# A change to a kernel

A Trainium2 kernel in Tile. Each change is traced through the code before it is run; then its result is given, and at the end why.

## The inputs

From the reference program:

~~~python
kernel_name = 'mk_prb_d2_jaxref_r4_e6f30c'
~~~

The reference program's inputs, by name, type and shape:

~~~text
L0_attn_x: float32 [8, 512, 256]
L0_attn_Wq: float32 [256, 1024]
L0_attn_bq: float32 [1024]
L0_attn_Wk: float32 [256, 1024]
L0_attn_bk: float32 [1024]
L0_attn_Wv: float32 [256, 1024]
L0_attn_bv: float32 [1024]
L0_attn_Wo: float32 [1024, 256]
L0_attn_bo: float32 [256]
L0_ffn_weight_int8: int8 [256, 256]
L0_ffn_weight_scale: float32 [256, 1]
L0_ffn_bias: float32 [256]
L1_attn_compare_left: float32 [256, 64]
L1_attn_compare_right: float32 [256, 64]
L1_attn_threshold: float32 [1]
L1_attn_gate_bias: float32 [1]
L1_ffn_W_r: float32 [256, 256]
L1_ffn_W_k: float32 [256, 256]
L1_ffn_W_v: float32 [256, 256]
L1_ffn_mu_r: float32 [256]
L1_ffn_mu_k: float32 [256]
~~~

## The kernel

This version passes the check below.

~~~python
from contextlib import ExitStack
import concourse.bass as bass
import concourse.tile as tile
from concourse import mybir
from concourse.masks import make_causal_mask, make_identity
from concourse._compat import with_exitstack
F32 = mybir.dt.float32
BF16 = mybir.dt.bfloat16
I8 = mybir.dt.int8
AF = mybir.ActivationFunctionType
ALU = mybir.AluOpType
AX = mybir.AxisListType
PSUM = bass.MemoryType.PSUM
P = 128
B, S, D = 8, 512, 256
H, L = 16, 64
NT = S // P
NK = D // P
NG = H // 4
NP = H // 2
KC = 64
WARM = 13
LN_EPS = 1e-5
Q_EPS = 1e-5
MASKED = -8e9
BIG = 3.0e38
Q = 32
NH = NP // 4
UNITS = ((15,), (14, 0), (13, 1), (12, 2), (11, 3), (10, 4), (9, 5), (8, 6), (7,))
RUNS = (UNITS[0:2], UNITS[2:4], UNITS[4:6], UNITS[6:8], UNITS[8:9])
PLACE = {i: n for n, i in enumerate(i for us in UNITS for i in us)}
BIAS = 2 * S
TURNS = BIAS + 3 * NP
ROUND = 12582912.0
@with_exitstack
def two_layers(
    ctx: ExitStack, tc, x, turns, Wq, Wk, Wv, Wo, w8, rows, sides, second, gates, out,
):
    nc = tc.nc
    const = ctx.enter_context(tc.tile_pool(name="const", bufs=1))
    big = ctx.enter_context(tc.tile_pool(name="big", bufs=2))
    small = ctx.enter_context(tc.tile_pool(name="small", bufs=8))
    xpool = ctx.enter_context(tc.tile_pool(name="xpool", bufs=1))
    far = ctx.enter_context(tc.tile_pool(name="far", bufs=1, space=bass.MemoryType.DRAM))
    ps = ctx.enter_context(tc.tile_pool(name="ps", bufs=8, space=PSUM))
    def bank(name):
        return ps.tile([P, S], F32, tag="b", name=name)
    def whole(name, columns=S):
        t = big.tile([P, NK * (S + 1)], F32, tag="big", name=name)
        return t[:, : NK * columns].rearrange("p (k n) -> p k n", k=NK)
    def tokens(b):
        return x[b].rearrange("(t p) c -> p t c", p=P)
    def output_tile(name):
        return xpool.tile([P, NT, D], F32, tag="x1", name=name, bufs=3)
    x1_far = [far.tile([P, NT * D], F32, name=f"x1f_{b}") for b in range(B - 1)]
    xn_far = [far.tile([P, 4, NK * S // 4], F32, name=f"xnf_{b}") for b in range(B)]
    def load_x(b, parts=1):
        t = xpool.tile([P, NT, D], F32, tag="x", name=f"x_{b}")
        for h in range(parts):
            rows = slice(h * NT // parts, (h + 1) * NT // parts)
            nc.sync.dma_start(t[:, rows, :], tokens(b)[:, rows, :])
        return t
    cs = const.tile([P, TURNS], F32, name="cs")
    wqkv = [const.tile([P, NG, NK, 4 * L], F32, name=f"w{n}") for n in "qkv"]
    def load_group(which, g, n=1):
        nc.sync.dma_start(wqkv[which][:, g : g + n], (Wq, Wk, Wv)[which][:, g : g + n])
    x_next = [load_x(0, 2)]
    load_group(0, 0)
    load_group(1, 0)
    nc.sync.dma_start(cs, turns)
    load_group(0, 1)
    load_group(1, 1)
    load_group(2, 0, 2)
    load_group(1, 2, 2)
    ident = const.tile([P, P], F32, name="ident")
    make_identity(nc, ident)
    warm = bank("warm")
    for _ in range(WARM):
        nc.tensor.matmul(warm[:, :P], ident, ident, start=True, stop=True)
    cmask = const.tile([P, S], F32, name="cmask")
    nc.gpsimd.memset(cmask, 0.0)
    for j in range(4):
        own = cmask[j * Q : j * Q + Q, S - Q :]
        nc.gpsimd.affine_select(
            out=own, in_=own, compare_op=ALU.is_ge, fill=MASKED, base=0,
            pattern=[[-1, Q]], channel_multiplier=1,
        )
    mhalf = const.tile([P, NT], F32, name="mhalf")
    nc.gpsimd.memset(mhalf, -0.5)
    crl = const.tile([P, NK, 2 * KC], F32, name="crl")
    w2 = wqkv[1].rearrange("p g k n -> p (g k n)")[:, : 3 * NK * D].rearrange(
        "p (j k n) -> p j k n", j=3, k=NK
    )
    gs = const.tile([P, 2 * NK + 2], F32, name="gs")
    nmus = const.tile([P, 2 * NK], F32, name="nmus")
    tg = gs[:, 2 * NK :]
    w8b = const.tile([P, NK, D], BF16, name="w8b")
    rw = const.tile([P, 3, D], F32, name="rw")
    bob = rw[:, 1, :]
    xs = const.tile([P, 2], F32, name="xs")
    def load_second():
        nc.scalar.dma_start(crl, sides.rearrange("(k p) n -> p k n", p=P))
        nc.scalar.dma_start(gs, gates)
    def spread_second():
        nc.vector.tensor_scalar(crl[:, :, :KC], crl[:, :, :KC], 1.0 / D**0.5, None, ALU.mult)
        nc.vector.tensor_scalar(nmus, gs[:, : 2 * NK], -1.0, 1.0, ALU.mult, ALU.add)
    def statistics(src, name, parts=1, power=True):
        st = small.tile([P, NT, 6], F32, tag="st", name=f"st_{name}", bufs=2)
        mv = small.tile([P, NT, 2], F32, tag="mv", name=f"mv_{name}", bufs=2)
        ve = small.tile([P, NT], F32, tag="ve", name=f"ve_{name}", bufs=2)
        rstd = small.tile([P, NT], F32, tag="rstd", name=f"rstd_{name}", bufs=2)
        for h in range(parts):
            rows = slice(h * NT // parts, (h + 1) * NT // parts)
            for t in range(NT)[rows]:
                nc.vector.bn_stats(st[:, t, :], src[:, t, :])
            for t in range(NT)[rows]:
                nc.vector.bn_aggr(mv[:, t, :], st[:, t, :])
            if power:
                nc.vector.tensor_scalar(ve[:, rows], mv[:, rows, 1], LN_EPS, None, ALU.add)
                nc.gpsimd.tensor_tensor(rstd[:, rows], ve[:, rows], mhalf[:, rows], ALU.pow)
        if power:
            return mv, rstd
        def later():
            nc.vector.tensor_scalar(ve, mv[:, :, 1], LN_EPS, None, ALU.add)
            nc.gpsimd.tensor_tensor(rstd, ve, mhalf, ALU.pow)
            return mv, rstd
        return later
    def normalise(src, dst, stats, engine=None):
        mv, rstd = stats
        for t in range(NT):
            (engine or nc.vector).tensor_scalar(
                dst[:, t, :], src[:, t, :], mv[:, t, 0:1], rstd[:, t : t + 1],
                ALU.subtract, ALU.mult,
            )
    x1s = {}
    def fetch_output(b, dst):
        x1s[b] = dst
        nc.sync.dma_start(dst.rearrange("p t n -> p (t n)"), x1_far[b])
    def fetch_input(b, r):
        r_ = r.rearrange("p (a n) -> p a n", a=4)
        for m in range(4):
            nc.sync.dma_start(r_[bass.ts(m, Q)], xn_far[b][:, m].rearrange("(a k) n -> k a n", a=4))
        return r
    def round_input(r):
        nc.gpsimd.tensor_scalar(r, r, xs[:, 1:2], ROUND, ALU.mult, ALU.add)
    def clip(r, xq):
        nc.vector.tensor_scalar(
            xq.rearrange("p (n a r) -> p n a r", a=4, r=Q), r.rearrange("p (a n r) -> p n a r", a=4, r=Q),
            -ROUND, -128.0, ALU.add, ALU.max,
        )
        nc.vector.tensor_scalar(xq, xq, 127.0, 127.0, ALU.min, ALU.min)
    def add_quantised(b, half, xq, u):
        rows = slice(2 * half, 2 * half + 2)
        acc = bank(f"acc_{b}_{half}").rearrange("p (j n) -> p j n", j=2)
        xq_ = xq.rearrange("p (k n) -> p k n", k=NK)
        for j in range(2):
            for k in range(NK):
                nc.tensor.matmul(
                    acc[:, j, :], xq_[:, k, bass.ts(2 * half + j, P)], w8b[:, k, :],
                    start=(k == 0), stop=(k == NK - 1),
                )
        u = u.rearrange("p (j n) -> p j n", j=2)
        for j in range(2):
            nc.vector.scalar_tensor_tensor(
                u[:, j, :], acc[:, j, :], xs[:, 0:1], rw[:, 0, :], ALU.mult, ALU.mult
            )
        nc.gpsimd.tensor_tensor(x1s[b][:, rows, :], x1s[b][:, rows, :], u, ALU.add)
    xns, xts, mixed, lr, pcs, sums = {}, {}, {}, {}, {}, {}
    def norm(b, dst):
        xns[b] = dst
        stats = statistics(x1s[b], f"b{b}")
        return lambda: normalise(x1s[b], dst, stats)
    def turn_input(b, dst):
        nc.vector.memset(dst[:, :, 0:1], 0.0)
        for k in range(NK):
            pb = bank(f"pyt_{b}_{k}")
            for t in range(NT):
                nc.tensor.transpose(
                    pb[:, bass.ts(t, P)], xns[b][:, t, bass.ts(k, P)], ident
                )
            nc.scalar.copy(dst[:, k, 1:], pb)
        xts[b] = dst
    def sides_of(b, one, two):
        pb = bank(f"plr_{b}")
        for k in range(NK):
            nc.tensor.matmul(
                pb, crl[:, k, :], xts[b][:, k, 1:], start=(k == 0), stop=(k == NK - 1)
            )
        nc.scalar.copy(one, pb)
        nc.sync.dma_start(two[:KC, :], one[KC:, :])
        nc.sync.dma_start(two[KC:, :], one[:KC, :])
        lr[b] = one, two
    first_sides = wqkv[0].rearrange("p g k n -> p (g k n)")[:, : 2 * S].rearrange(
        "p (t s) -> p t s", t=2
    )
    with ExitStack() as c0:
        c0.enter_context(tc.manual_schedule())
        def pool(name, bufs, **kw):
            return c0.enter_context(tc.tile_pool(name=name, bufs=bufs, **kw))
        work = pool("work", 1)
        qk = pool("qk", 4)
        prob = pool("prob", 4)
        attp = pool("att", 4)
        away = pool("away", 2, space=bass.MemoryType.DRAM)
        def line(name):
            return work.tile([P, S], F32, tag="w", name=name, bufs=2)
        wo = work.tile([P, NP, D], F32, name="wo")
        rest = {}
        def load_rest():
            rest[0] = work.tile([P, NK, D // 4], mybir.dt.int32, tag="xq", name="w8i")
            for dst, src in (
                (wo, Wo.rearrange("(c p) n -> p c n", p=P)),
                (rest[0], w8.rearrange("(k p) n -> p k n", p=P)),
                (rw, rows.to_broadcast([P, 3 * D]).rearrange("p (r n) -> p r n", r=3)),
            ):
                nc.scalar.dma_start(dst, src)
        def spread_rest():
            nc.vector.tensor_copy(w8b, rest.pop(0).bitcast(I8))
        xnT = {}
        amax = work.tile([P, B], F32, name="amax")
        normed, seen = {}, {}
        def look_at(b, power=True):
            xt = x_next.pop(0)
            seen[b] = xt, statistics(xt, f"a{b}", parts=2 if b == 0 else 1, power=power)
        def norm_input(b, engine=None):
            xt, stats = seen.pop(b)
            normalise(xt, xt, stats() if callable(stats) else stats, engine)
            normed[b] = xt
        def greatest_of(b):
            nc.vector.tensor_reduce(
                amax[:, b : b + 1], normed[b], AX.XY, ALU.max, apply_absolute_value=True
            )
        def prepare(b):
            norm_input(b)
            greatest_of(b)
        def turned_input(b):
            t = big.tile([P, NK * (S + 1)], F32, tag="big", name=f"xnT_{b}")[:, : NK * S]
            xnT[b] = t.rearrange("p (a k n) -> p k a n", a=4, k=NK)
            return t
        def turn_x(b):
            xn = normed.pop(b)
            t = work.tile([P, 4, NK, NT, Q], F32, tag="xnl", name=f"xs_{b}")
            for k in range(NK):
                nc.vector.transpose(
                    t[:, :, k].rearrange("p m t r -> p t m r"),
                    xn[:, :, bass.ts(k, P)].rearrange("p t (m q) -> p t m q", m=4),
                )
            nc.sync.dma_start(
                xn_far[b], t.rearrange("p m k t r -> p m (k t r)")
            )
            fetch_input(b, turned_input(b))
        def keep_input(b):
            flat = kept.pop(b).rearrange("p (a n) -> p a n", a=4)
            for m in range(4):
                nc.sync.dma_start(
                    xn_far[b][:, m].rearrange("(a k) n -> k a n", a=4), flat[bass.ts(m, Q)]
                )
        kept = {}
        def transpose_x(b):
            xn = normed.pop(b)
            kept[b] = turned_input(b)
            for k in range(NK):
                pb = bank(f"pxt_{b}_{k}")
                for t in range(NT):
                    nc.tensor.transpose(
                        pb[:, bass.ts(t, P)], xn[:, t, bass.ts(k, P)], ident
                    )
                nc.scalar.copy(
                    xnT[b][:, k].rearrange("p a (t r) -> p t a r", r=Q),
                    pb.rearrange("p (t a r) -> p t a r", a=4, r=Q),
                )
            if b > 0:
                keep_input(b)
        spread = {}
        def greatest():
            m = small.tile([P, 1], F32, tag="m", name="m", bufs=1)
            nc.vector.tensor_reduce(m, amax, AX.X, ALU.max)
            spread[0] = line("mm")[:, :P]
            nc.vector.tensor_copy(spread[0], m.to_broadcast([P, P]))
        def scale_of_x():
            pb = bank("pmax")
            nc.tensor.transpose(pb[:, :P], spread.pop(0), ident)
            g = small.tile([P, 1], F32, tag="g", name="g", bufs=1)
            nc.vector.tensor_reduce(g, pb[:, :P], AX.X, ALU.max)
            nc.vector.tensor_scalar(xs[:, 0:1], g, 1.0 / 127.0, Q_EPS, ALU.mult, ALU.max)
            nc.vector.reciprocal(xs[:, 1:2], xs[:, 0:1])
        atts = {}
        def fetch(b):
            x1s[b] = output_tile(f"x1_{b}")
            nc.sync.dma_start(x1s[b], tokens(b))
        def add_biases(b):
            for t in range(NT):
                nc.gpsimd.tensor_tensor(x1s[b][:, t, :], x1s[b][:, t, :], bob, ALU.add)
        products = {}
        def output_product(at, half):
            pw = bank(f"pw_{at}_{half}").rearrange("p (j n) -> p j n", j=2)
            for j in range(2):
                tok = bass.ts(2 * half + j, P)
                for p in range(4):
                    nc.tensor.matmul(
                        pw[:, j, :], atts[at, p][:, tok], wo[:, 4 * (at % NH) + p, :],
                        start=(p == 0), stop=(p == 3),
                    )
            products[at, half] = pw
        def add_output(at, half):
            b, g = divmod(at, NH)
            rows = slice(2 * half, 2 * half + 2)
            nc.vector.tensor_tensor(
                x1s[b][:, rows, :], products.pop((at, half)), x1s[b][:, rows, :], ALU.add
            )
            if g == NH - 1 and half == 1 and b < B - 1:
                nc.sync.dma_start(x1_far[b], x1s[b].rearrange("p t n -> p (t n)"))
        def finish(at):
            for half in range(2):
                output_product(at, half)
                add_output(at, half)
        heads_of, vs = {}, {}
        evicted, stores = {}, {}
        def project_qk(at, which):
            b, g = divmod(at, NG)
            w = wqkv[which]
            l, y = (
                prob.tile([P, 2, S], F32, tag="p", name=f"{tag}_{at}_{which}") if at == 1 else
                work.tile([P, 2, S], F32, tag=tag, name=f"{tag}_{at}_{which}", bufs=2) for tag in "ly"
            )
            for t in range(2):
                pb = bank(f"pq_{at}_{which}_{t}")
                for k in range(NK):
                    nc.tensor.matmul(
                        pb.rearrange("p (t a r) -> p t a r", a=4, r=Q), w[:, g, k, bass.ts(t, P)],
                        xnT[b][:, k].rearrange("p a (t r) -> p t a r", r=Q),
                        start=(k == 0), stop=(k == NK - 1),
                    )
                bias = BIAS + which * NP + 2 * g + t
                nc.scalar.activation(l[:, t, :], pb, AF.Identity, bias=cs[:, bias : bias + 1])
            for n in range(4):
                nc.sync.dma_start(y[bass.ts(n ^ 1, Q)], l[bass.ts(n, Q)])
            evicted[at, which] = l, y
        def turn_qk(at, which):
            turn_own(at, which)
            turn_other(at, which)
        def times(dst, src, first):
            table = cs[:, first : first + S]
            nc.vector.tensor_tensor(
                dst, src, table[:, None, :].to_broadcast([P, 2, S]), ALU.mult
            )
        def turn_own(at, which):
            h = qk.tile([P, 2, S], F32, tag=f"h{which}", name=f"h_{at}_{which}")
            times(h, evicted[at, which][0], 0)
            heads_of[at, which] = h
        def turn_other(at, which, engine=None):
            _, y = evicted.pop((at, which))
            h = heads_of[at, which]
            times(y, y, S)
            (engine or nc.gpsimd).tensor_tensor(h, h, y, ALU.add)
        def project_v(at, halves=(0, 1)):
            b, g = divmod(at, NH)
            if 0 in halves:
                stores[at] = away.tile([4, P, NT * P], F32, tag="v", name=f"va_{at}")
            for half in halves:
                v = work.tile([P, 4, 2, P], F32, tag="v", name=f"v_{at}_{half}", bufs=2)
                for j in range(2):
                    pb = bank(f"pv_{at}_{half}_{j}")
                    for k in range(NK):
                        nc.tensor.matmul(
                            pb.rearrange("p (g n) -> p g n", g=2),
                            xnT[b][:, k, 2 * half + j],
                            wqkv[2][:, 2 * g : 2 * g + 2, k, :],
                            start=(k == 0), stop=(k == NK - 1),
                        )
                    nc.scalar.copy(v[:, :, j, :], pb.rearrange("p (r n) -> p r n", r=4))
                nc.sync.dma_start(
                    stores[at][:, :, half * 2 * P : half * 2 * P + 2 * P].rearrange("r p n -> p r n"),
                    v.rearrange("p r t n -> p r (t n)"),
                )
        def load_v(at):
            there = stores.pop(at)
            vs[at] = work.tile([P, 4, NT, P], F32, tag="vr", name=f"vr_{at}")
            for j in range(4):
                nc.sync.dma_start(
                    vs[at][j * Q : j * Q + Q].rearrange("p c t n -> p c (t n)"),
                    there[j].rearrange("(c k) n -> k c n", c=4),
                )
        scored, chances, turned, sums_of, weighed = {}, {}, {}, {}, {}
        def scores(at, run):
            for us in RUNS[run]:
                banks = [bank(f"sc_{at}_{us[0]}_{e}") for e in range(2)]
                col = 0
                for i in us:
                    n = Q * (i + 1)
                    scored[at, i] = [b[:, col : col + n] for b in banks]
                    for j in range(4):
                        q, k = (heads_of[2 * at + j // 2, which] for which in range(2))
                        for e in range(2):
                            rows = slice(e * L, e * L + L)
                            nc.tensor.matmul(
                                scored[at, i][e][j * Q : j * Q + Q, :],
                                q[rows, j % 2, bass.ts(i, Q)], k[rows, j % 2, :n],
                                start=True, stop=True,
                            )
                    col += n
        def soften(at, run):
            if at not in sums_of:
                sums_of[at] = [
                    small.tile([P, 2 * len(PLACE)], F32, tag=f"{n}16", name=f"{n}_{at}", bufs=2)
                    for n in ("nm", "sm", "rs")
                ]
            nm, sm, _ = sums_of[at]
            for us in RUNS[run]:
                if (at, run) == (last, 0):
                    p = qk.tile([P, 2, S], F32, tag="h0", name=f"p_{at}_{us[0]}")
                elif (at, run) == (0, len(RUNS) - 1):
                    p = work.tile([P, 2, S], F32, tag="xnl", name=f"p_{at}_{us[0]}")
                else:
                    p = prob.tile([P, 2, S], F32, tag="p", name=f"p_{at}_{us[0]}")
                col = 0
                for i in us:
                    n = Q * (i + 1)
                    chances[at, i] = p[:, :, col : col + n]
                    for e, sc in enumerate(scored.pop((at, i))):
                        c = 2 * PLACE[i] + e
                        nc.vector.tensor_tensor_reduce(
                            p[:, e, col : col + n], sc, cmask[:, S - n :], -1.0 / L**0.5, BIG,
                            ALU.add, ALU.min, nm[:, c : c + 1],
                        )
                        nc.scalar.activation(
                            p[:, e, col : col + n], p[:, e, col : col + n], AF.Exp,
                            bias=nm[:, c : c + 1], scale=-1.0, accum_out=sm[:, c : c + 1],
                        )
                    col += n
        def divide(at, run, on_act=False):
            _, sm, rs = sums_of[at]
            for us in RUNS[run]:
                first = 2 * PLACE[us[0]]
                which = slice(first, first + 2 * len(us))
                nc.vector.reciprocal(rs[:, which], sm[:, which])
                for i in us:
                    for e in range(2):
                        c = 2 * PLACE[i] + e
                        p = chances[at, i][:, e, :]
                        if on_act and us is RUNS[run][-1]:
                            nc.scalar.activation(p, p, AF.Copy, scale=rs[:, c : c + 1])
                        else:
                            nc.gpsimd.tensor_scalar(p, p, rs[:, c : c + 1], 1.0, ALU.mult, ALU.mult)
        def pitch(c):
            return NT * 4 - 4 * c - 1
        def turn(at, run):
            if at not in turned:
                turned[at] = [
                    prob.tile([P, 2, 4 * pitch(c) + 1, Q], F32, tag=f"t{c}", name=f"t_{at}_{c}", bufs=1)
                    for c in range(NT)
                ]
            for i in (i for us in RUNS[run] for i in us):
                p = chances.pop((at, i))
                for c in range(i // 4 + 1):
                    n = min(4, i + 1 - 4 * c)
                    at_ = i - 4 * c
                    nc.vector.transpose(
                        turned[at][c][:, :, at_ : at_ + (n - 1) * pitch(c) + 1 : pitch(c), :],
                        p[:, :, c * P : c * P + n * Q].rearrange("p e (c n) -> p e c n", n=Q),
                    )
        half = S // Q // 2
        by_turns = [0, *(i for n in range(1, half - 1) for i in (n, 2 * half - 1 - n)), half - 1, half, 2 * half - 1]
        def weigh(at):
            t = turned.pop(at)
            banks = [bank(f"av_{at}_{j}") for j in range(4)]
            for i in by_turns:
                c, m = divmod(i, 4)
                for j in range(4):
                    rows = slice(j * Q, j * Q + Q)
                    for e in range(2):
                        nc.tensor.matmul(
                            banks[j][e * L : e * L + L, i * Q :],
                            vs[at][rows, c, m, bass.ts(e, L)],
                            t[c][rows, e, m * pitch(c) + m : m * pitch(c) + NT * 4 - 4 * c, :],
                            start=(i == by_turns[0]), stop=(i == by_turns[-1]),
                        )
            weighed[at] = banks
        def keep_weighed(at):
            g = at % NH
            for j, av in enumerate(weighed.pop(at)):
                atts[at, j] = attp.tile([P, S], F32, tag="att", name=f"att_{at}_{j}")
                bv = BIAS + 2 * NP + 4 * g + j
                nc.scalar.activation(atts[at, j], av, AF.Identity, bias=cs[:, bv : bv + 1])
        cuts = {}
        def cut(pool_, shape, tag, n, length=NT * D):
            t = pool_.tile(shape, F32, tag=tag, name=f"cut_{tag}", bufs=1)
            axes = " ".join("abcd"[: len(shape) - 1])
            t = t.rearrange(f"p {axes} -> p ({axes})")
            cuts[tag] = [t[:, k * length : (k + 1) * length] for k in range(n)]
        def by_tokens(t):
            return t.rearrange("p (t n) -> p t n", t=NT)
        late = {}
        def fetch_late(b):
            if b < B - 1:
                tag, k = {2: ("vr", 0), 3: ("vr", 1), 4: ("t1", 0), 5: ("t1", 1), 6: ("t2", 0)}[b]
                fetch_output(b, by_tokens(cuts[tag][k]))
            if b > 2:
                late[b] = fetch_input(b, cuts["wo"][b % 2])
        def round_late(b):
            round_input(late[b])
        def clip_late(b):
            xq = work.tile([P, NK * S], BF16, tag="xq", name=f"xq_{b}")
            clip(late.pop(b), xq)
            return xq
        def complete(b, xq):
            for half in range(2):
                add_quantised(b, half, xq, line(f"u_{b}_{half}"))
        def mix_before(b, s):
            mx = work.tile([P, NK, S], F32, tag="yl"[s], name=f"mix_{b}_{s}", bufs=2)
            for k in range(NK):
                nc.scalar.activation(
                    mx[:, k, :], xts[b][:, k, :S], AF.Copy,
                    scale=nmus[:, s * NK + k : s * NK + k + 1],
                )
            mixed[b, s] = mx
        def mix_own(b, s):
            mx = mixed[b, s]
            for k in range(NK):
                if b > 1 and s == 0:
                    own = line(f"own_{b}_{k}")
                    nc.scalar.activation(
                        own, xts[b][:, k, 1:], AF.Copy, scale=gs[:, s * NK + k : s * NK + k + 1]
                    )
                    nc.gpsimd.tensor_tensor(mx[:, k, :], mx[:, k, :], own, ALU.add)
                    continue
                nc.vector.scalar_tensor_tensor(
                    mx[:, k, :], xts[b][:, k, 1:], gs[:, s * NK + k : s * NK + k + 1], mx[:, k, :],
                    ALU.mult, ALU.add,
                )
        def compare(b):
            one, two = lr.pop(b)
            es = [qk.tile([P, 2, S], F32, tag="h0", name=f"e_{b}_{n}") for n in range(2)]
            nm = small.tile([P, NT], F32, tag="nm4", name=f"nm4_{b}", bufs=2)
            nb = small.tile([P, NT], F32, tag="nb4", name=f"nb4_{b}", bufs=2)
            sm = small.tile([P, NT], F32, tag="sm4", name=f"sm4_{b}", bufs=2)
            rs = small.tile([P, NT], F32, tag="rs4", name=f"rs4_{b}", bufs=2)
            cs_ = [bank(f"c_{b}_{i}") for i in range(NT)]
            for i in range(NT):
                left, right = (one, two) if i % 2 == 0 else (two, one)
                rows = slice(i % 2 * KC, i % 2 * KC + KC)
                nc.tensor.matmul(
                    cs_[i], left[rows, bass.ts(i, P)], right[rows, :], start=True, stop=True
                )
            for i, c in enumerate(cs_):
                nc.vector.tensor_reduce(nm[:, i : i + 1], c, AX.X, ALU.max, negate=True)
                if i % 2:
                    two_ = slice(i - 1, i + 1)
                    nc.vector.tensor_scalar(
                        nb[:, two_], nm[:, two_], tg[:, 1:2], tg[:, 1:2], ALU.subtract, ALU.add
                    )
            moves = []
            for i, c in enumerate(cs_):
                e = es[i // 2][:, i % 2, :]
                nc.scalar.activation(
                    e, c, AF.Exp, bias=nb[:, i : i + 1], accum_out=sm[:, i : i + 1]
                )
                nc.vector.scalar_tensor_tensor(
                    e, c, tg[:, 0:1], e, ALU.is_gt, ALU.mult
                )
                if i % 2 and by_squares(b):
                    moves.append(turn_squares(b, i // 2, es[i // 2]))
            nc.vector.reciprocal(rs, sm)
            pcs[b], sums[b] = moves or es, rs
        def key(b):
            xk = mixed.pop((b, 1))
            kk = prob.tile([P, NK, S], F32, tag="p", name=f"kk_{b}")
            for m in range(NK):
                pb = bank(f"pk_{b}_{m}")
                for k in range(NK):
                    nc.tensor.matmul(
                        pb, w2[:, 1, k, bass.ts(m, P)], xk[:, k, :],
                        start=(k == 0), stop=(k == NK - 1),
                    )
                nc.scalar.activation(kk[:, m, :], pb, AF.Relu)
                nc.gpsimd.tensor_tensor(kk[:, m, :], kk[:, m, :], kk[:, m, :], ALU.mult)
            return kk
        def gate(b):
            xr = mixed.pop((b, 0))
            r = prob.tile([P, NT, D], F32, tag="p", name=f"gate_{b}")
            for half in range(2):
                pb = bank(f"pg_{b}_{half}").rearrange("p (j n) -> p j n", j=2)
                for j in range(2):
                    for k in range(NK):
                        nc.tensor.matmul(
                            pb[:, j, :], xr[:, k, bass.ts(2 * half + j, P)], w2[:, 0, k, :],
                            start=(k == 0), stop=(k == NK - 1),
                        )
                nc.scalar.activation(r[:, 2 * half : 2 * half + 2, :], pb, AF.Sigmoid)
            return r
        def value(b, half, r, kk):
            rows = slice(2 * half, 2 * half + 2)
            pb = bank(f"pvv_{b}_{half}").rearrange("p (j n) -> p j n", j=2)
            for j in range(2):
                for k in range(NK):
                    nc.tensor.matmul(
                        pb[:, j, :], kk[:, k, bass.ts(2 * half + j, P)], w2[:, 2, k, :],
                        start=(k == 0), stop=(k == NK - 1),
                    )
            nc.vector.tensor_tensor(r[:, rows, :], pb, r[:, rows, :], ALU.mult)
            nc.gpsimd.tensor_tensor(r[:, rows, :], r[:, rows, :], x1s[b][:, rows, :], ALU.add)
        def by_squares(b):
            return 0 < b < B - 1
        def turn_squares(b, n, e):
            there = qk.tile([P, 4, 2, Q, NT], F32, tag="h1", name=f"stc_{b}_{n}")
            for i in range(2):
                nc.vector.transpose(
                    there[:, :, i].rearrange("p m q c -> p c m q"),
                    e[:, i, :].rearrange("p (c m k) -> p c m k", c=NT, m=4),
                )
            between = away.tile([Q, 4, 2, 4, Q * NT], F32, tag="sq", name=f"sq_{b}_{n}")
            for a in range(4):
                nc.sync.dma_start(
                    between[:, :, :, a].rearrange("k m i x -> k (m i) x"),
                    there[bass.ts(a, Q)].rearrange("k m i q c -> k (m i) (q c)"),
                )
            def move():
                here = qk.tile([P, 2, 4, Q * NT], F32, tag="h1", name=f"ptc_{b}_{n}")
                for m in range(4):
                    nc.sync.dma_start(
                        here[bass.ts(m, Q)].rearrange("k i a x -> k (i a x)"),
                        between[:, m].rearrange("k i a x -> k (i a x)"),
                    )
                return here.rearrange("p i a (q c) -> p i c (a q)", c=NT)
            return move
        def turn_chances(b):
            es = pcs.pop(b)
            pt = [qk.tile([P, 2, NT, P], F32, tag="h1", name=f"ptc_{b}_{n}") for n in range(2)]
            for i in range(NT):
                tr = bank(f"trc_{b}_{i}").rearrange("p (m n) -> p m n", m=NT)
                for m in range(NT):
                    nc.tensor.transpose(tr[:, m, :], es[i // 2][:, i % 2, bass.ts(m, P)], ident)
                if i % 2 == 0:
                    nc.scalar.copy(pt[i // 2][:, i % 2], tr)
                else:
                    nc.vector.tensor_copy(pt[i // 2][:, i % 2], tr)
            return pt
        def end(b, ats, pt, r, y):
            rs, xn = sums[b], xns[b]
            for at in ats:
                po = bank(f"po_{b}_{at}").rearrange("p (j n) -> p j n", j=2)
                for j in range(2):
                    for m in range(NT):
                        nc.tensor.matmul(
                            po[:, j, :], pt[at // 2][:, j, m], xn[:, m, :],
                            start=(m == 0), stop=(m == NT - 1),
                        )
                for j in range(2):
                    i = at + j
                    nc.vector.scalar_tensor_tensor(
                        y[:, i, :], po[:, j, :], rs[:, i : i + 1], r[:, i, :],
                        ALU.mult, ALU.add,
                    )
                    if b == B - 1:
                        nc.sync.dma_start(out[b].rearrange("(t p) c -> p t c", p=P)[:, i, :], y[:, i, :])
                if b < B - 1:
                    nc.sync.dma_start(
                        out[b].rearrange("(t p) c -> p t c", p=P)[:, at : at + 2, :], y[:, at : at + 2, :]
                    )
        last = B * NH - 1
        def project(at, which):
            for half in range(2):
                project_qk(2 * at + half, which)
        look_at(0)
        prepare(0)
        transpose_x(0)
        project_qk(0, 0)
        turn_own(0, 0)
        project_qk(0, 1)
        x_next.append(load_x(1))
        turn_other(0, 0)
        turn_own(0, 1)
        project_qk(1, 0)
        turn_other(0, 1)
        look_at(1, power=False)
        turn_own(1, 0)
        project_qk(1, 1)
        load_group(0, 2, 2)
        turn_own(1, 1)
        turn_other(1, 0, nc.vector)
        turn_other(1, 1, nc.vector)
        project_v(0)
        norm_input(1, nc.gpsimd)
        project_qk(2, 1)
        keep_input(0)
        load_group(2, 2, 2)
        scores(0, 0)
        soften(0, 0)
        turn_own(2, 1)
        scores(0, 1)
        project_qk(2, 0)
        soften(0, 1)
        divide(0, 0)
        turn_other(2, 1)
        turn_own(2, 0)
        greatest_of(1)
        turn(0, 0)
        divide(0, 1, on_act=True)
        turn_other(2, 0)
        project_qk(3, 1)
        load_v(0)
        scores(0, 2)
        project_qk(3, 0)
        soften(0, 2)
        transpose_x(1)
        turn_own(3, 1)
        divide(0, 2)
        turn_other(3, 1)
        turn(0, 1)
        scores(0, 3)
        project_v(1, (0,))
        soften(0, 3)
        scores(0, 4)
        soften(0, 4)
        project_v(1, (1,))
        turn_qk(3, 0)
        divide(0, 3, on_act=True)
        divide(0, 4)
        turn(0, 2)
        x_next.append(load_x(2))
        turn(0, 3)
        project(2, 1)
        for at in range(1, last):
            b, g = divmod(at, NH)
            two = at + 2 <= last
            if g == 0 and b < B - 1:
                fetch(b)
            scores(at, 0)
            turn(at - 1, 4)
            soften(at, 0)
            if at == last - 3:
                scale_of_x()
            weigh(at - 1)
            keep_weighed(at - 1)
            if at == 1:
                load_rest()
                load_second()
                fetch(0)
            turn_qk(2 * at + 2, 1)
            load_v(at)
            if at in (last - 3, last - 2):
                s_ = at - last + 3
                fetch_output(s_, output_tile(f"x1e_{s_}"))
                xnl = fetch_input(s_, work.tile([P, NK * S], F32, tag="xnl", name=f"xnl_{s_}"))
            divide(at, 0)
            turn_qk(2 * at + 3, 1)
            if at == last - 2:
                first_norm = norm(0, xpool.tile([P, NT, D], F32, tag="x", name="yn_0"))
            scores(at, 1)
            soften(at, 1)
            turn(at, 0)
            if at == 2:
                look_at(2)
            elif at == 4:
                spread_rest()
                spread_second()
            elif g == 1 and 1 <= b < B - 2:
                look_at(b + 2)
            divide(at, 1)
            if at == last - 1:
                first_norm()
            project(at + 1, 0)
            if at in (last - 3, last - 2):
                round_input(xnl)
            scores(at, 2)
            soften(at, 2)
            turn_qk(2 * at + 2, 0)
            turn(at, 1)
            if at in (last - 3, last - 2):
                xq = work.tile([P, NK * S], BF16, tag="xq", name=f"xq_{s_}")
                clip(xnl, xq)
            divide(at, 2)
            if at == 2:
                prepare(2)
            elif g == 1 and 1 <= b < B - 2:
                prepare(b + 2)
            if g == 0 and b < B - 1:
                turn_x(b + 1)
                if b + 2 < B:
                    x_next.append(load_x(b + 2))
            if at == last - 1:
                turn_qk(2 * at + 3, 0)
            if at == 1:
                nc.gpsimd.tensor_tensor(bob, bob, rw[:, 2, :], ALU.add)
                add_biases(0)
            project_v(at + 1)
            if at == last - 1:
                break
            scores(at, 3)
            soften(at, 3)
            turn_qk(2 * at + 3, 0)
            turn(at, 2)
            divide(at, 3)
            scores(at, 4)
            soften(at, 4)
            if at in (last - 3, last - 2):
                for half in range(2):
                    add_quantised(s_, half, xq, line(f"u_{s_}_{half}"))
            finish(at - 1)
            turn(at, 3)
            if two:
                project(at + 2, 1)
            divide(at, 4)
            if g == 0 and b < B - 1:
                add_biases(b)
            if at == last - 4:
                greatest()
        at = last
        scores(at - 1, 3)
        soften(at - 1, 3)
        nc.sync.dma_start(w2, second.rearrange("j (k p) n -> p j k n", p=P))
        turn(at - 1, 2)
        divide(at - 1, 3)
        scores(at - 1, 4)
        soften(at - 1, 4)
        output_product(at - 2, 0)
        scores(at, 0)
        soften(at, 0)
        add_output(at - 2, 0)
        divide(at - 1, 4)
        output_product(at - 2, 1)
        turn_input(0, whole("yt_0", S + 1))
        for s in (1, 0):
            mix_before(0, s)
        turn(at - 1, 3)
        turn(at - 1, 4)
        add_output(at - 2, 1)
        fetch(B - 1)
        divide(at, 0)
        scores(at, 1)
        soften(at, 1)
        weigh(at - 1)
        for s in (1, 0):
            mix_own(0, s)
        stats_1 = statistics(x1s[1], "b1")
        divide(at, 1)
        keep_weighed(at - 1)
        load_v(at)
        late[2] = fetch_input(2, work.tile([P, NK * S], F32, tag="xnl", name="xnl_2"))
        add_biases(B - 1)
        turn(at, 0)
        scores(at, 2)
        soften(at, 2)
        sides_of(0, first_sides[:, 0, :], first_sides[:, 1, :])
        turn(at, 1)
        divide(at, 2)
        scores(at, 3)
        soften(at, 3)
        for half in range(2):
            output_product(at - 1, half)
        turn(at, 2)
        divide(at, 3)
        for half in range(2):
            add_output(at - 1, half)
        scores(at, 4)
        soften(at, 4)
        turn(at, 3)
        divide(at, 4)
        kk = key(0)
        turn(at, 4)
        r = gate(0)
        round_late(2)
        weigh(at)
        xq = clip_late(2)
        keep_weighed(at)
        cut(work, [P, 4, NT, P], "vr", 2)
        fetch_late(2)
        cut(prob, [P, 2, 4 * pitch(0) + 1, Q], "t0", 3)
        xns[1] = by_tokens(cuts["t0"][1])
        normalise(x1s[1], xns[1], stats_1)
        for half in range(2):
            value(0, half, r, kk)
        compare(0)
        finish(at)
        held = {}
        for b in range(B):
            if b == 0:
                cut(prob, [P, 2, 4 * pitch(1) + 1, Q], "t1", 2)
                cut(prob, [P, 2, 4 * pitch(2) + 1, Q], "t2", 1)
                cut(work, [P, NP, D], "wo", 2)
            if b + 3 < B:
                fetch_late(b + 3)
            y = work.tile([P, NT, D], F32, tag="v", name=f"y_{b}", bufs=2)
            if b > 0:
                compare(b)
                kk = key(b)
            if b > 1:
                end(b - 1, (0,), *held[b - 1])
                if b + 1 < B:
                    normal = norm(b + 1, by_tokens(cuts["t0"][(b + 1) % 3]))
                end(b - 1, (2,), *held.pop(b - 1))
            if by_squares(b):
                pt = [move() for move in pcs.pop(b)]
            if b > 1 and b + 1 < B:
                normal()
            if b > 0 and b + 2 < B:
                xq = clip_late(b + 2)
            if b > 0:
                r = gate(b)
            if b + 1 < B:
                turn_input(b + 1, whole(f"yt_{b + 1}", S + 1))
            if b == 0 or b == B - 1:
                pt = turn_chances(b)
            if b + 2 < B:
                complete(b + 2, xq)
            if b + 1 < B:
                sides_of(
                    b + 1, *(attp.tile([P, S], F32, tag="att", name=f"lr_{b + 1}_{n}") for n in range(2))
                )
                mix_before(b + 1, 1)
                mix_own(b + 1, 1)
            if b > 0:
                for half in range(2):
                    value(b, half, r, kk)
            if b + 1 < B:
                mix_before(b + 1, 0)
            if b + 3 < B:
                round_late(b + 3)
            if b + 1 < B:
                mix_own(b + 1, 0)
            if by_squares(b):
                held[b] = pt, r, y
            else:
                end(b, (0,), pt, r, y)
                if b == 0:
                    normal = norm(b + 2, by_tokens(cuts["t0"][(b + 2) % 3]))
                end(b, (2,), pt, r, y)
                if b == 0:
                    normal()
def _layouts(i):
    import numpy as np
    def groups(a):
        return np.asarray(a).reshape(NK, P, NG, 4 * L).transpose(1, 2, 0, 3)
    def heads(a, n):
        return np.asarray(a).reshape(n, H, L // 2, 2).transpose(0, 1, 3, 2).reshape(n, H * L)
    def cols(a):
        return np.asarray(a).reshape(-1, P).T
    def side(names, axis):
        return np.concatenate([np.asarray(i[n]) for n in names], axis=axis)
    angle = np.arange(S, dtype=np.float32)[None, :] * (
        np.float32(1.0)
        / np.float32(10000.0) ** (np.float32(2.0) * np.arange(L // 2, dtype=np.float32) / np.float32(L))
    )[:, None]
    return {
        "x": i["L0_attn_x"],
        "turns": np.concatenate(
            [np.tile(np.cos(angle), (4, 1)),
             np.tile(np.concatenate([-np.sin(angle), np.sin(angle)]), (2, 1)),
             cols(heads(i["L0_attn_bq"], 1)), cols(heads(i["L0_attn_bk"], 1)), cols(i["L0_attn_bv"])],
            axis=1,
        ),
        "Wq": groups(heads(i["L0_attn_Wq"], D)), "Wk": groups(heads(i["L0_attn_Wk"], D)),
        "Wv": groups(i["L0_attn_Wv"]), "Wo": i["L0_attn_Wo"],
        "w8": np.ascontiguousarray(np.asarray(i["L0_ffn_weight_int8"]).T).view(np.int32),
        "rows": np.concatenate(
            [np.asarray(i[n]).reshape(1, D) for n in ("L0_ffn_weight_scale", "L0_ffn_bias", "L0_attn_bo")],
            axis=1,
        ),
        "sides": side(("L1_attn_compare_left", "L1_attn_compare_right"), 1),
        "second": np.stack([np.asarray(i[f"L1_ffn_W_{n}"]).T for n in "rkv"]),
        "gates": np.concatenate(
            [cols(i["L1_ffn_mu_r"]), cols(i["L1_ffn_mu_k"]),
             np.tile(side(("L1_attn_threshold", "L1_attn_gate_bias"), 0).reshape(1, 2), (P, 1))],
            axis=1,
        ),
    }
def kernel(**inputs):
    import numpy as np
    import concourse.bacc as bacc
    from concourse.bass_utils import run_bass_kernel_spmd
    nc = bacc.Bacc("TRN2", target_bir_lowering=False, num_devices=1)
    arrays, args = {}, []
    for name, a in _layouts(inputs).items():
        a = np.ascontiguousarray(a)
        arrays[f"in_{name}"] = a
        args.append(
            nc.dram_tensor(f"in_{name}", a.shape, mybir.dt.from_np(a.dtype), kind="ExternalInput").ap()
        )
    args.append(nc.dram_tensor("out_0", (B, S, D), F32, kind="ExternalOutput").ap())
    with tile.TileContext(nc) as tc:
        two_layers(tc, *args)
    r = run_bass_kernel_spmd(nc, [arrays], core_ids=[0])
    return r.results[0]["out_0"]
~~~

## The check

Each version is built for the chip and then run in the instruction-level simulator with its race detector on. The run must end, and the outputs must be finite and agree with the reference within bounds. A version can fail by a data race, a semaphore race, a deadlock, NaN or inf, wrong values, a read of memory that it has not written, or a refusal by the build. The simulator fills memory that was never written with NaN and refuses most reads of bytes that still belong to an earlier tile. Tile gives a tile its slot at its first write; tiles of one tag take their slots in the order in which the code first writes them, while other ready work may be reordered; a deadlock over slots is found when the kernel is built. The race detector takes semaphore waits and drains, with what follows from them, as order. Queue order serves between TensorE's matmuls and transposes, except in the row-tile case below; on another engine it does not order a compute instruction's write after an earlier compute instruction's read, whatever the distance. It also counts as data races, when nothing orders them, two engines on one PSUM bank and 32-partition quadrant, reads included; two matmuls from different row tiles of one tiling mode into one bank and quadrant; and two Pool instructions in which different Q7 cores both read or both write the same 16 partitions, the cores being counted from each operand's start partition. A wait on an engine's compute instruction covers its earlier compute instructions. Most reads of SBUF or PSUM bytes last written under another tensor's name are refused, padding included.

## Change 1, to the kernel above

~~~diff
--- before.py
+++ after.py
@@ -233,12 +233,15 @@
         def prepare(b):
             norm_input(b)
             greatest_of(b)
+        whole_input = {}
         def turned_input(b):
             t = big.tile([P, NK * (S + 1)], F32, tag="big", name=f"xnT_{b}")[:, : NK * S]
-            xnT[b] = t.rearrange("p (a k n) -> p k a n", a=4, k=NK)
+            whole_input[b] = t
+            xnT[b] = t.rearrange("p (k a n) -> p k a n" if b < 3 else "p (a k n) -> p k a n", a=4, k=NK)
             return t
         def turn_x(b):
             xn = normed.pop(b)
+            turned_input(b)
             t = work.tile([P, 4, NK, NT, Q], F32, tag="xnl", name=f"xs_{b}")
             for k in range(NK):
                 nc.vector.transpose(
@@ -248,27 +251,21 @@
             nc.sync.dma_start(
                 xn_far[b], t.rearrange("p m k t r -> p m (k t r)")
             )
-            fetch_input(b, turned_input(b))
         def keep_input(b):
-            flat = kept.pop(b).rearrange("p (a n) -> p a n", a=4)
             for m in range(4):
-                nc.sync.dma_start(
-                    xn_far[b][:, m].rearrange("(a k) n -> k a n", a=4), flat[bass.ts(m, Q)]
-                )
-        kept = {}
+                for k in range(NK):
+                    nc.sync.dma_start(
+                        xn_far[b][:, m].rearrange("(a q) (k n) -> k q a n", a=4, k=NK)[k],
+                        xnT[b][bass.ts(m, Q), k],
+                    )
         def transpose_x(b):
             xn = normed.pop(b)
-            kept[b] = turned_input(b)
+            turned_input(b)
             for k in range(NK):
-                pb = bank(f"pxt_{b}_{k}")
+                pb = bank(f"pxt_{b}_{k}").rearrange("p (a t r) -> p a t r", a=4, t=NT)
                 for t in range(NT):
-                    nc.tensor.transpose(
-                        pb[:, bass.ts(t, P)], xn[:, t, bass.ts(k, P)], ident
-                    )
-                nc.scalar.copy(
-                    xnT[b][:, k].rearrange("p a (t r) -> p t a r", r=Q),
-                    pb.rearrange("p (t a r) -> p t a r", a=4, r=Q),
-                )
+                    nc.tensor.transpose(pb[:, :, t], xn[:, t, bass.ts(k, P)], ident)
+                nc.scalar.copy(xnT[b][:, k], pb.rearrange("p a t r -> p a (t r)"))
             if b > 0:
                 keep_input(b)
         spread = {}
@@ -759,6 +756,8 @@
             divide(at, 1)
             if at == last - 1:
                 first_norm()
+            if g == 0 and 1 < b < B - 1:
+                turn_x(b + 1)
             project(at + 1, 0)
             if at in (last - 3, last - 2):
                 round_input(xnl)
@@ -774,18 +773,22 @@
                 prepare(2)
             elif g == 1 and 1 <= b < B - 2:
                 prepare(b + 2)
-            if g == 0 and b < B - 1:
-                turn_x(b + 1)
+            if g == 0 and 1 < b < B - 1:
+                fetch_input(b + 1, whole_input[b + 1])
                 if b + 2 < B:
                     x_next.append(load_x(b + 2))
             if at == last - 1:
-                turn_qk(2 * at + 3, 0)
+                turn_own(2 * at + 3, 0)
+                turn_other(2 * at + 3, 0, nc.vector)
             if at == 1:
                 nc.gpsimd.tensor_tensor(bob, bob, rw[:, 2, :], ALU.add)
                 add_biases(0)
             project_v(at + 1)
             if at == last - 1:
                 break
+            if at == 2:
+                transpose_x(2)
+                x_next.append(load_x(3))
             scores(at, 3)
             soften(at, 3)
             turn_qk(2 * at + 3, 0)
@@ -881,19 +884,18 @@
             if b + 3 < B:
                 fetch_late(b + 3)
             y = work.tile([P, NT, D], F32, tag="v", name=f"y_{b}", bufs=2)
+            if b == 1:
+                xq = clip_late(b + 2)
             if b > 0:
                 compare(b)
                 kk = key(b)
+            if b > 1 and b + 1 < B:
+                normal()
             if b > 1:
-                end(b - 1, (0,), *held[b - 1])
-                if b + 1 < B:
-                    normal = norm(b + 1, by_tokens(cuts["t0"][(b + 1) % 3]))
-                end(b - 1, (2,), *held.pop(b - 1))
+                end(b - 1, (0, 2), *held.pop(b - 1))
             if by_squares(b):
                 pt = [move() for move in pcs.pop(b)]
-            if b > 1 and b + 1 < B:
-                normal()
-            if b > 0 and b + 2 < B:
+            if b > 1 and b + 2 < B:
                 xq = clip_late(b + 2)
             if b > 0:
                 r = gate(b)
@@ -918,6 +920,8 @@
                 round_late(b + 3)
             if b + 1 < B:
                 mix_own(b + 1, 0)
+            if b > 0 and b + 2 < B:
+                normal = norm(b + 2, by_tokens(cuts["t0"][(b + 2) % 3]))
             if by_squares(b):
                 held[b] = pt, r, y
             else:
~~~

### Trace

1. The hunks in order.
   - `turned_input` stores `whole_input[b]` and views `xnT[b]` as `(k a n)` for b < 3, else `(a k n)` (tag "big", 2 slots).
   - `turn_x` calls `turned_input` and loses its `fetch_input`.
   - `keep_input` makes 8 DMAs from `xnT[b]`.
   - `transpose_x` writes each transpose into a stepped bank view and copies plainly.
   - In the loop, `turn_x(b + 1)` moves before `project(at + 1, 0)` for 1 < b < 7. `fetch_input` stays late, and b = 2 gets `transpose_x(2)` at `at == 2`.
   - At `at == last - 1` one addition moves from Pool to Vector.
   - In the tail, `clip_late(3)`, `normal()`, `norm` and `end` change places.

2. Layout. `xn_far[b][:, m]` is [128, 256]. The view `"(a q) (k n) -> k q a n"[k]` is [32, 4, 128], and `xnT[b][bass.ts(m, Q), k]` is [32, 4, 128]. Element (a, q, k, n) lands where `flat` put it before, so `fetch_input(0)`, `(1)` and `(2)` read the same DRAM layout. For b ≥ 3 the `(a k n)` view still agrees with `fetch_input`'s `"p (a n) -> p a n"`, whose n is (k, t, r).

3. Does the stepped transpose put tokens in the right place? Column a·32 + r of token tile t goes to `pb[:, a, t, r]`. The plain copy gives `xnT[b][:, k]` as a, (t r). `project_qk` splits `a (t r)` and `project_v` takes a run of 128 at fixed a, so both agree. The output has 128 fp32 columns in one 2 KiB bank; the pairing rule in the Trainium skill's PSUM page concerns 1- and 2-byte transposes, not this one. Whether the builder compares the output's rank with the input's is not printed. `weigh` already gives `matmul` a 2-D output with a 3-D moving operand, which suggests that counts are what matter.

4. Batch 2. `NH` is 2 and `last` is 15. At `at` = 2, `prepare(2)` fills `normed[2]` before `transpose_x(2)`, and `load_x(3)` follows it into the one "x" slot. `look_at(3)` at `at` = 3 pops that tile. `xnT_2` is first written after `project_v(3)` in the slot of `xnT_0`, whose last readers were `project_v(1, (1,))`, `project_qk(3, 0)` and `keep_input(0)`. `project(4, 1)`, the first read of `xnT[2]`, comes later in the same trip. `xn_far[2]` is filled by `keep_input(2)`, so the later `fetch_input(2)` has a writer.

5. Batches 3 to 7. `turn_x` runs at `at` = 4, 6, 8, 10, 12. `normed[b + 1]` comes from `prepare` at the odd trip before. At `at` = 4, `turned_input(3)` writes nothing; `xnT_3` takes its slot at `fetch_input(3, whole_input[3])`. `xnT_1` has been finished since `project_v(3)` and its `keep_input`. No slot problem arises in "big".

6. The staging tile of `turn_x` is `work.tile(..., tag="xnl", name=f"xs_{b}")`, and `work` is `pool("work", 1)`, so the tag has one slot. At `at` = 4 the earlier holder is `p_0_7`, last read by `turn(0, 4)` in trip 1. At 6, 8 and 10 the holder is the previous `xs`, last read by its DMA to `xn_far`. These trips close.

7. Who else holds "xnl" at `at` = 12? `if at in (last - 3, last - 2):` names 12 and 13. In trip 12, `xnl = fetch_input(s_, work.tile([P, NK * S], F32, tag="xnl", name=f"xnl_{s_}"))` writes `xnl_0`, giving it the only slot. Also 12 = 6·2 + 0, so g = 0 and b = 6, and `1 < b < B - 1` holds: `turn_x(7)` runs in this trip.

8. The order in trip 12 is: fetch `xnl_0`; `divide(at, 1)`; `turn_x(7)`; `project(13, 0)`; `round_input(xnl)`; `scores`, `soften`, `turn_qk`, `turn(at, 1)`; `clip(xnl, xq)`. Before the change, `turn_x(7)` stood after `clip`, when `xnl_0` had no reader left. Now the first `nc.vector.transpose` into `xs_7` stands between the write of `xnl_0` and its last reads.

9. Can `xnl_0` be released without that transpose? Release needs `round_input` on Pool and `clip`, whose `nc.vector.tensor_scalar` read is on Vector. Pool's rounding needs only the DMA and `xs`, so it may finish. `clip` is later on Vector than the transpose that waits for the slot. In written order, Vector stops at `xs_7`, and the instruction that would free the slot is behind it on the same engine. The Trainium skill's PSUM page calls the VectorE queue strict FIFO, so nothing passes on the chip side. The cycle has two members: `xs_7` needs `clip`, and `clip` needs Vector to get past `xs_7`.

10. Could the scheduler lift `clip` over the transposes? `clip` does not depend on `xs_7`, so a free scheduler could do so by treating it as ready work. This section, however, is entered with `c0.enter_context(tc.manual_schedule())`, which points to instructions being kept in the written order. That manager's inside is not printed, so this stays the one uncertainty. The one-slot tags checked elsewhere, such as "vr" (`load_v(at)` after `weigh(at - 1)`) and "t0" to "t3", are written only after their previous holder's last reader in code order, which suits a fixed order.

11. The last attention trip. `turn_own` then `turn_other(..., nc.vector)` makes the same sum. Vector reads SBUF tiles at partition 0, which is legal.

12. The tail. At b = 1, `clip_late(3)` follows `round_late(3)` of b = 0, and `complete(2, xq)` has read the previous "xq". `norm(3)` at the end of b = 1 follows `complete(3)`. `normal()` at b = 2 writes `cuts["t0"][0]`, while `end(1)` reads part 1. At b = 3 it writes part 1, whose last reader `end(1)` was in b = 2. At b = 6 it writes part 1 (7 % 3) while `end(5)` reads part 2. `mv` and `rstd` have two slots and one outstanding user. `end(b - 1, (0, 2), ...)` keeps the same pieces. Nothing fails here.

13. Weighing. Layouts, batch 2 and the tail hold. The one-slot tag "xnl" in trip 12 does not: `xs_7` is to be first written while `xnl_0` still awaits `round_input` and `clip`, the latter on the same engine and later in code. With the manual order kept, the build should find a slot deadlock before any value is computed. The forecast is a deadlock; the main way out would be reordering of `clip`.

Verdict before the run: it deadlocks (chance of passing: 14 in 100).

### Result

The version deadlocked.

~~~text
DeadlockException: Deadlock detected!
Tile xs_7_7524 (needed by I-7525, InstStreamTranspose from kernel.py::247) is waiting for a slot of tag 'xnl' of pool 'work' (bufs=1); all of that tag's slots are held by xnl_0_7429.
Tile sc_12_9_0_7663 (needed by I-7665, InstMatmult from kernel.py::393) is waiting for a slot of tag 'b' of pool 'ps' (bufs=8); all of that tag's slots are held by pv_13_0_0_7644, pv_13_0_1_7648, pv_13_1_0_7654, pv_13_1_1_7658, sc_12_10_0_7575, sc_12_10_1_7576, sc_12_11_0_7557, sc_12_11_1_7558.
If the tiles on a line above must be live at the same time, raise bufs= for their tag or give some of them another tag.
  line 984, in kernel: with tile.TileContext(nc) as tc:
~~~

## Trying a fix

Steps 7 to 9 found this. xs_7 is turn_x(7)'s staging tile, and xnl_0 holds the one slot of "xnl" until clip, later in trip 12. The waiting sc_12_9_0 is a consequence. Only trip 12 needs its turn_x after clip again.

~~~diff
--- before.py
+++ after.py
@@ -757,5 +757,5 @@
             if at == last - 1:
                 first_norm()
-            if g == 0 and 1 < b < B - 1:
+            if g == 0 and 1 < b < B - 2:
                 turn_x(b + 1)
             project(at + 1, 0)
@@ -775,4 +775,6 @@
                 prepare(b + 2)
             if g == 0 and 1 < b < B - 1:
+                if b == B - 2:
+                    turn_x(b + 1)
                 fetch_input(b + 1, whole_input[b + 1])
                 if b + 2 < B:
~~~

In trip 12 xs_7 is now first written after clip, the last reader of xnl_0, and its store precedes xnl_1 in trip 13. Batches 3 to 6 keep the early turn_x. No tile or byte is added, and xnT_7 is still fetched before project(14, 1). The remaining risk is a fault that the deadlock hid, in the stepped transpose, the split stores or the tail order; their recount finds none, so a pass is likely. Chance of passing: 85 in 100.

The patched version passed the check.

The run confirms that no slot deadlock remains and that the layouts, batch 2 and the tail pass together; no hunk was tested alone, and the patched version was not run on a chip. The patch cures the fault for the check, since `xs_7` is first written after the last read of `xnl_0`. It gives up only the early `turn_x` of batch 7.

## Why change 1 failed

The rule, from the check text: a tile gets its slot at its first write, and with one slot that write waits until the previous holder is released. The release must not stand behind the write in an order that is kept. Before the change, `turn_x(b + 1)` stood after `clip(xnl, xq)` in the trip, which protected the one "xnl" slot.

On a chip. The build stops while the instructions are being ordered, so no program exists and nothing reaches a chip.

The trace in hindsight. Steps 7 to 9 decided it and hold: g = 0 and b = 6 at trip 12, one "xnl" slot, and `clip` behind the transpose on Vector. The trips with the early `turn_x` were 4, 6, 8, 10 and 12, and only 12 meets an unread `xnl_0`.

Step 10 rested on the unprinted inside of `manual_schedule()`; the result shows that `clip` was not moved ahead of the transposes. The trace did not foresee the line about the PSUM banks, which likely follows from the first. Step 4 calls `project(4, 1)` the first read of `xnT[2]`; `keep_input(2)`, inside `transpose_x(2)`, reads it earlier, and `project(4, 1)` is only the first projection to do so. The verdict does not rest on this. The patched version keeps the layouts, batch 2 and the tail of steps 2 to 5 and 12, and it passes.

To carry over. When a first write into a tag whose slots can all be held is moved earlier under manual order, check every trip of the loop, the special-cased ones included, for a holder of that tag whose last use now stands behind the write on the same engine, or waits for work that does.
